# A change to a kernel

A Trainium2 kernel in Tile for eight cores. Each change is traced through the code before it is run; then its result is given, and at the end why.

## The inputs

From the reference program:

~~~python
kernel_name = 'mk_xattn_ffn_d1_seqx_r8_a82ac8'
~~~

The reference program's inputs, by name, type and shape, before any split over the cores:

~~~text
x: bfloat16 [4, 256, 512]
ctx_4096: bfloat16 [4, 1601, 512]
L0_xattn_Wq: bfloat16 [1536, 512]
L0_xattn_Wk: bfloat16 [384, 512]
L0_xattn_Wv: bfloat16 [384, 512]
L0_xattn_Wo: bfloat16 [512, 1536]
L0_ffn_W_gate: bfloat16 [512, 8]
L0_ffn_b_gate: bfloat16 [8]
L0_ffn_W_e: bfloat16 [8, 512, 512]
L0_ffn_b_e: bfloat16 [8, 512]
~~~

## The kernel

This version passes the check below.

~~~python
import concourse.bass as bass
import concourse.tile as tile
from concourse.masks import make_identity
from concourse import mybir
from concourse.libnrt import (
    TRN2_NUM_CORES_PER_NODE as NODE,
    PhysicalAddress,
    get_dma_mask_from_physical,
    logical_to_physical_core_id,
)
from concourse.kernels.custom_comms.operand import DstId, remote_transfer
BF = mybir.dt.bfloat16
F32 = mybir.dt.float32
U32 = mybir.dt.uint32
AF = mybir.ActivationFunctionType
ALU = mybir.AluOpType
ENG = mybir.EngineType
AX = mybir.AxisListType
D, S_CTX, NQ, HD = 512, 1601, 256, 96
NKEY = S_CTX + NQ
NT = 15
LAST = NKEY - 14 * 128
NE = 8
ALL = [list(range(8))]
def input_shard_spec():
    b = ("core_a", "core_b")
    return {"x": (b, None, None), "ctx_4096": (b, None, None)}
def ksz(t):
    return LAST if t == NT - 1 else 128
def kernel(tc, ins, outs):
    nc = tc.nc
    x, ctx = ins["x"], ins["ctx_4096"]
    wq, wk, wv, wo = (ins["L0_xattn_" + n] for n in ("Wq", "Wk", "Wv", "Wo"))
    wg, bg, we, be = (ins["L0_ffn_" + n] for n in ("W_gate", "b_gate", "W_e", "b_e"))
    out = outs[0]
    scale = 1.0 / (HD ** 0.5)
    with (
        tc.sbuf_pool(name="c", bufs=1) as cp,
        tc.sbuf_pool(name="w", bufs=2) as wp,
        tc.psum_pool(name="ps", bufs=1) as pp,
        tc.tile_pool(name="dr", bufs=1, space=bass.MemoryType.DRAM) as dp,
    ):
        def ps_s():
            return pp.tile([128, 2, 512], F32, name="ps_s", tag="s", bufs=3)
        def ps_m(dt=F32):
            return pp.tile([128, 2048 // mybir.dt.size(dt)], dt, name="ps_m", tag="m", bufs=2)
        ident = cp.tile([128, 128], BF, name="ident")
        make_identity(nc, ident[:])
        ones = cp.tile([1, 128], BF, name="ones")
        nc.vector.memset(ones[:], 1.0)
        nhalf = cp.tile([128, 1], F32, name="nhalf")
        nc.vector.memset(nhalf[:], -0.5)
        iota = cp.tile([128, NE], F32, name="iota")
        for e in range(NE):
            nc.gpsimd.memset(iota[:, e : e + 1], float(e))
        V = cp.tile([128, NT, 2, 98], BF, name="V")
        nc.gpsimd.memset(V[:, :, :, 96:97], 1.0)
        warm = cp.tile([1, 1], F32, name="warm")
        nc.vector.memset(warm[:], 0.0)
        nc.scalar.activation(warm[:], warm[:], AF.Exp)
        hT = cp.tile([128, 4, 1872], BF, name="hT")
        wkT = cp.tile([128, 4, 192], BF, name="wkT")
        wvT = cp.tile([128, 4, 192], BF, name="wvT")
        wqT = cp.tile([128, 2, 4, 384], BF, name="wqT")
        woT = cp.tile([128, 6, 512], BF, name="woT")
        xt = cp.tile([128, 2, 512], BF, name="xt")
        xo = cp.tile([128, 512], BF, name="xo")
        nc.scalar.dma_start(out=xt[:, 0, :], in_=x[0, 0:128, :])
        nc.scalar.dma_start(out=xt[:, 1, :], in_=x[0, 128:256, :])
        def tr_in(o, i_):
            nc.sync.dma_start_transpose(out=o, in_=i_)
        tr_in(hT[:, :, 0:512], ctx[0, 0:512, :])
        hb = nc.sync.partition_id() % 2
        hb_pe = nc.tensor.partition_id() % 2
        tr_in(wkT[:], wk[bass.ds(hb * 192, 192), :])
        tr_in(wqT[:, 0], wq[bass.ds(hb * 768, 384), :])
        tr_in(wvT[:], wv[bass.ds(hb * 192, 192), :])
        tr_in(hT[:, :, 512:1024], ctx[0, 512:1024, :])
        tr_in(wqT[:, 1], wq[bass.ds(hb * 768 + 384, 384), :])
        tr_in(hT[:, :, 1024:1600], ctx[0, 1024:1600, :])
        tr_in(woT[:], wo[:, bass.ds(hb * 768, 768)])
        wet = cp.tile([128, NE, 4, 512], BF, name="wet")
        nc.sync.dma_start(out=xo[:], in_=x[0, bass.ds(hb * 128, 128), :])
        for e in range(NE):
            nc.sync.dma_start(out=wet[:, e], in_=we[e].rearrange("(c p) h -> p c h", p=128))
        xn = cp.tile([128, 2, 512], BF, name="xn")
        xst = cp.tile([128, 2, 6], F32, name="xst")
        xmv = cp.tile([128, 2, 2], F32, name="xmv")
        xrs = cp.tile([128, 2, 2], F32, name="xrs")
        dpw = cp.tile([128, 2], F32, name="dpw")
        nc.gpsimd.memset(dpw[:], 1.0)
        nc.gpsimd.tensor_tensor(dpw[:, 1:2], dpw[:, 0:1], nhalf[:], op=ALU.pow)
        for i in range(2):
            nc.vector.bn_stats(xst[:, i, :], xt[:, i, :])
            nc.vector.bn_aggr(xmv[:, i, :], xst[:, i, :])
        nc.vector.tensor_scalar(xrs[:, 0, :], xmv[:, :, 1], 1e-5, None, op0=ALU.add)
        nc.gpsimd.tensor_tensor(xrs[:, 1, :], xrs[:, 0, :], nhalf[:].to_broadcast([128, 2]), op=ALU.pow)
        for i in range(2):
            nc.vector.tensor_scalar(xn[:, i, :], xt[:, i, :], xmv[:, i, 0:1], xrs[:, 1, i : i + 1], op0=ALU.subtract, op1=ALU.mult)
        with nc.allow_non_contiguous_dma(reason="one row"):
            nc.gpsimd.dma_start(
                out=hT[:, :, 1600:1601],
                in_=ctx[0, 1600:1601, :].rearrange("o (c p) -> p c o", p=128),
            )
        wgt = cp.tile([128, 4, NE], BF, name="wgt")
        bgt = cp.tile([1, NE], BF, name="bgt")
        bet = cp.tile([1, NE, 512], BF, name="bet")
        nc.gpsimd.dma_start(out=wgt[:], in_=wg[:, :].rearrange("(c p) e -> p c e", p=128))
        nc.gpsimd.dma_start(out=bgt[:], in_=bg[:].rearrange("(o e) -> o e", o=1))
        nc.gpsimd.dma_start(out=bet[:], in_=be[:, :].rearrange("(o e) h -> o e h", o=1))
        def ln_transpose():
            for i in range(2):
                pt = ps_m(BF)
                for c in range(4):
                    nc.tensor.transpose(pt[:, c * 128 : (c + 1) * 128], xn[:, i, c * 128 : (c + 1) * 128], ident[:])
                (nc.scalar.copy if i else nc.vector.tensor_copy)(
                    hT[:, :, S_CTX + i * 128 : S_CTX + (i + 1) * 128],
                    pt[:, 0:512].rearrange("p (c t) -> p c t", c=4),
                )
        KT = cp.tile([HD, 2, 1872], BF, name="KT")
        QT = cp.tile([HD, 2, 2, 4, 128], BF, name="QT")
        def kk(u, i):
            k0 = i * 512
            n = min(512, NKEY - k0)
            pst = ps_s()[0:HD, 0, 0:n]
            for c in range(4):
                nc.tensor.matmul(pst, wkT[:, c, u * HD : u * HD + HD], hT[:, c, k0 : k0 + n], start=(c == 0), stop=(c == 3))
            nc.vector.tensor_copy(KT[:, u, k0 : k0 + n], pst)
        def qq(u, half):
            pst = ps_s()[0:HD, 0, :]
            tok = S_CTX + 128 * (hb_pe if half else 1 - hb_pe)
            for a in range(4):
                for c in range(4):
                    nc.tensor.matmul(
                        pst[:, a * 128 : a * 128 + 128], wqT[:, u, c, a * HD : a * HD + HD], hT[:, c, bass.ds(tok, 128)],
                        start=(a == 0 and c == 0), stop=(c == 3), skip_group_check=True,
                    )
            nc.vector.tensor_copy(QT[:, u, half].rearrange("p a q -> p (a q)"), pst)
        def v_job(t, pst, col):
            n = ksz(t)
            for c in range(4):
                nc.tensor.matmul(
                    pst[0:n, col : col + 192], hT[:, c, t * 128 : t * 128 + n], wvT[:, c, :],
                    start=(c == 0 and col == 0), stop=(c == 3), skip_group_check=True,
                )
        def v_pair(r):
            pst = ps_s()[:, 0, :]
            ts_ = [t for t in (2 * r, 2 * r + 1) if t < NT]
            for k, t in enumerate(ts_):
                v_job(t, pst, k * 192)
            n = ksz(ts_[-1])
            nc.vector.tensor_copy(
                V[0:n, ts_[0] : ts_[-1] + 1, :, 0:96],
                pst[0:n, 0 : 192 * len(ts_)].rearrange("p (t u d) -> p t u d", t=len(ts_), u=2),
            )
        On = cp.tile([128, 2, 768], BF, name="On")
        OT = cp.tile([128, 2, 6, 128], BF, name="OT")
        def s_round(u, half, r):
            buf = ps_s()
            P = wp.tile([128, 2, 512], BF, name="P", tag="P", bufs=4)
            ts_ = [t for t in (2 * r, 2 * r + 1) if t < NT]
            for k, t in enumerate(ts_):
                nc.tensor.matmul(
                    buf[0 : ksz(t), k, :], KT[:, u, t * 128 : t * 128 + ksz(t)], QT[:, u, half], start=True, stop=True
                )
            n, m = ksz(ts_[-1]), len(ts_)
            nc.scalar.activation(P[0:n, 0:m, :], buf[0:n, 0:m, :], AF.Exp, scale=scale)
            return P
        def av(u, r, P, po):
            for k in range(2):
                t = 2 * r + k
                if t >= NT:
                    continue
                n = ksz(t)
                for a in range(4):
                    nc.tensor.matmul(
                        po[:, a * 97 : a * 97 + 97], P[0:n, k, a * 128 : (a + 1) * 128], V[0:n, t, u, 0:97],
                        start=(t == 0 and a == 0), stop=(t == NT - 1), skip_group_check=True,
                    )
        def o_norm_last(u, half, po):
            pv = po[:, 0:388].rearrange("p (a d) -> p a d", a=4)
            r = wp.tile([128, 4], F32, name="rl", tag="rl")
            nc.vector.reciprocal(r[:], pv[:, :, 96])
            nc.vector.tensor_tensor(
                On[:, half, u * 384 : u * 384 + 384].rearrange("p (a d) -> p a d", a=4),
                pv[:, :, 0:96], r[:].unsqueeze(2).to_broadcast([128, 4, 96]), op=ALU.mult,
            )
        def o_norm(u, half, po):
            pv = po[:, 0:388].rearrange("p (a d) -> p a d", a=4)
            l = pv[:, :, 96]
            r = wp.tile([128, 4, 3], F32, name="r", tag="r")
            nc.vector.tensor_scalar(r[:, :, 0], l, 1e-25, 1e25, op0=ALU.max, op1=ALU.min)
            nc.vector.tensor_tensor(r[:, :, 1], r[:, :, 0], l, op=ALU.is_equal)
            nc.vector.tensor_tensor(r[:, :, 0], r[:, :, 1], l, op=ALU.mult)
            nc.vector.reciprocal(r[:, :, 2], r[:, :, 0])
            nc.vector.tensor_tensor(
                On[:, half, u * 384 : u * 384 + 384].rearrange("p (a d) -> p a d", a=4),
                pv[:, :, 0:96], r[:, :, 2:3].to_broadcast([128, 4, 96]), op=ALU.mult,
            )
        def o_trans(u, half):
            pt = ps_m(BF)
            for j in range(3):
                nc.tensor.transpose(pt[:, j * 128 : (j + 1) * 128], On[:, half, u * 384 + j * 128 : u * 384 + (j + 1) * 128], ident[:])
            nc.vector.tensor_copy(OT[:, half, 3 * u : 3 * u + 3, :], pt[:, 0:384].rearrange("p (j q) -> p j q", j=3))
        def o_proj(half, py, js, first, last):
            for j in js:
                nc.tensor.matmul(py, OT[:, half, j, :], woT[:, j, :], start=(first and j == js[0]), stop=(last and j == js[-1]))
        recv = cp.tile([128, 2, 512], BF, name="recv")
        ypart = cp.tile([128, 2, 512], BF, name="ypart")
        def send(stream, shared, plan):
            with tc.collective(replica_groups=ALL, shared_outs=[shared], sems=1, stream=stream) as cc:
                for arm in tc.SwitchCoreId([ENG.Pool], n=4 * NODE):
                    phys = [logical_to_physical_core_id(lg, arm.node_id_4 & 1, trn_type="TRN2") for lg in range(NODE)]
                    me = phys.index(arm.pa.phys)
                    rank, base = me % 8, me - me % 8
                    to, src, dst, expect = plan(rank)
                    mask = get_dma_mask_from_physical(arm.pa.phys, phys[base + to])
                    pa = PhysicalAddress.from_phys(phys[base + to])
                    cc.remote_dma_fused([
                        remote_transfer(
                            dst_ids=[DstId(rid=pa.rid, pnc=pa.pnc)], dma_engine_mask=mask,
                            remote_sem=cc.sems[0].sem, src=src, dst=dst,
                        )
                    ])
                    n_inc = sum(
                        bin(get_dma_mask_from_physical(phys[base + f], arm.pa.phys)).count("1") for f in expect
                    )
                    if n_inc:
                        cc.wait_inc(cc.sems[0], n_inc, acquire=[shared])
        warm_t = cp.tile([128, 512], BF, name="warm_t")
        nc.vector.memset(warm_t[:], 0.0)
        def keep_warm(n, pst, cols=512):
            for _ in range(n):
                nc.tensor.matmul(pst[:, 0:cols], warm_t[:, 0:128], warm_t[:, 0:cols], start=True, stop=True, skip_group_check=True)
        order = tc.manual_schedule(engines={ENG.PE})
        order.__enter__()
        keep_warm(11, ps_m())
        kk(0, 0)
        ln_transpose()
        qq(0, 1)
        fill_s = {(0, r): [lambda r=r: v_pair(r + 1)] for r in range(7)}
        fill = {
            (0, 0): lambda: kk(0, 1), (0, 2): lambda: kk(0, 2), (0, 4): lambda: kk(0, 3), (0, 5): lambda: qq(0, 0),
            (1, 0): lambda: qq(1, 0), (1, 1): lambda: kk(1, 0), (1, 3): lambda: kk(1, 1), (1, 5): lambda: kk(1, 2),
            (1, 7): lambda: kk(1, 3), (2, 3): lambda: qq(1, 1),
        }
        passes = [(0, 1), (0, 0), (1, 0), (1, 1)]
        seq = [(p, i) for p in range(4) for i in range(8)]
        po = None
        late = {}
        def late_pass(p):
            u, half = passes[p]
            o_trans(u, half)
            if p == 2:
                py = ps_m()
                o_proj(half, py[:, 0:512], range(6), True, True)
                nc.vector.tensor_copy(ypart[:, 0, :], py[:, 0:512])
                nc.vector.tensor_tensor(ypart[:, 1, :], py[:, 0:512], ypart[:, 0, :], op=ALU.subtract)
                nc.gpsimd.tensor_copy(recv[:, 0, 0:1], woT[:, 5, 511:512])
                send("pair", recv[:], lambda r: (r ^ 1, ypart[:], recv[:], [r ^ 1]))
        P = {seq[0]: s_round(0, 1, 0)}
        v_pair(0)
        for k, (p, i) in enumerate(seq):
            u, half = passes[p]
            if k + 1 < len(seq):
                p2, i2 = seq[k + 1]
                P[p2, i2] = s_round(*passes[p2], i2)
            for f in fill_s.get((p, i), []):
                f()
            if i == 0:
                po = ps_m()
            if k == len(seq) - 1:
                py = [ps_s()[:, 0, 0:256], ps_m()[:, 0:256]]
                for h in range(2):
                    cs = slice(h * 256, h * 256 + 256)
                    nc.tensor.matmul(py[h], ident[:], xo[:, cs], start=True, stop=False)
                    for j in range(3):
                        nc.tensor.matmul(py[h], OT[:, 1, j, :], woT[:, j, cs], start=False, stop=False)
                    for q in range(2):
                        nc.tensor.matmul(py[h], ident[:], recv[:, q, cs], start=False, stop=False)
            av(u, i, P[p, i], po)
            if (p, i) in fill:
                fill[p, i]()
            if i == 1 and p > 0:
                late_pass(p - 1)
            if i == 7:
                (o_norm_last if p == 3 else o_norm)(u, half, po)
        x1 = cp.tile([128, 512], F32, name="x1")
        nc.gpsimd.tensor_copy(dpw[:, 1:2], recv[:, 0, 0:1])
        nc.gpsimd.tensor_tensor(dpw[:, 1:2], dpw[:, 0:1], nhalf[:], op=ALU.pow)
        xc = cp.tile([128, 512], F32, name="xc")
        xhl = cp.tile([128, 2, 512], BF, name="xhl")
        xT = cp.tile([128, 2, 4, 128], BF, name="xT")
        CH = [(0, 256, (2, 2, 2, 2)), (256, 128, (4, 4)), (384, 128, (4, 2, 2))]
        banks = [[], [], []]
        def bias(ch, tl):
            c0, w, per = CH[ch]
            k = len(banks[ch])
            e0, n = sum(per[:k]), per[k]
            banks[ch].append(tl[:, 0 : n * w])
            nc.tensor.matmul(banks[ch][k], ones[:], bet[:, e0 : e0 + n, c0 : c0 + w], start=True, stop=False)
        def ffn(ch, k):
            c0, w, per = CH[ch]
            e0, n = sum(per[:k]), per[k]
            for c in range(4):
                nc.tensor.matmul(
                    banks[ch][k], xT[:, 0, c, :], wet[:, e0 : e0 + n, c, c0 : c0 + w], start=False, stop=(c == 3),
                )
        sA, sB = ps_s(), ps_s()
        keep_warm(1, sA[:, 0, :])
        for k in range(2):
            bias(0, sA[:, k, :])
        o_trans(1, 1)
        for c0 in (0, 256):
            for j in range(3, 6):
                nc.tensor.matmul(py[c0 // 256], OT[:, 1, j, :], woT[:, j, c0 : c0 + 256], start=False, stop=(j == 5))
        st = wp.tile([128, 2, 6], F32, name="st2")
        mv = wp.tile([128, 2], F32, name="mv2")
        rs = wp.tile([128, 2], F32, name="rs2")
        for hf in range(2):
            nc.vector.bn_stats(st[:, hf, :], py[hf])
        nc.vector.bn_aggr(mv[:], st[:])
        nc.vector.tensor_scalar(rs[:, 1:2], mv[:, 1:2], 1e-5, None, op0=ALU.add)
        nc.gpsimd.tensor_tensor(rs[:, 0:1], rs[:, 1:2], nhalf[:], op=ALU.pow)
        for h in range(2):
            cs = slice(h * 256, h * 256 + 256)
            nc.vector.tensor_scalar(xc[:, cs], py[h], mv[:, 0:1], None, op0=ALU.subtract)
            nc.scalar.copy(x1[:, cs], py[h])
        keep_warm(5, sB[:, 0, :])
        for k in range(2):
            bias(0, sB[:, k, :])
        for c0 in (0, 256):
            nc.vector.tensor_scalar(xhl[:, 0, c0 : c0 + 256], xc[:, c0 : c0 + 256], rs[:, 0:1], None, op0=ALU.mult)
        def x_trans(k):
            pt = ps_m(BF)
            for c in range(4):
                nc.tensor.transpose(pt[:, c * 128 : (c + 1) * 128], xhl[:, k, c * 128 : (c + 1) * 128], ident[:])
            ptv = pt[:, 0:512].rearrange("p (c t) -> p c t", c=4)
            if k:
                nc.vector.tensor_copy(xT[:, k], ptv)
            else:
                nc.vector.tensor_copy(xT[:, k, 0:2], ptv[:, 0:2])
                nc.scalar.copy(xT[:, k, 2:4], ptv[:, 2:4])
        x_trans(0)
        nc.vector.scalar_tensor_tensor(
            xhl[:, 1, :], xc[:], rs[:, 0:1], xhl[:, 0, :], op0=ALU.mult, op1=ALU.subtract
        )
        sC = ps_s()
        for k in range(2):
            bias(1, sC[:, k, :])
        zt = {}
        def relu(ch, k):
            c0, w, per = CH[ch]
            for j in range(per[k]):
                e = sum(per[:k]) + j
                z = cp.tile([128, w], F32, name=f"z{ch}_{e}")
                zt[ch, e] = z
                nc.scalar.activation(z[:], banks[ch][k][:, j * w : (j + 1) * w], AF.Relu)
        ffn(0, 0)
        x_trans(1)
        ffn(0, 1)
        pg = ps_m()
        for k in range(2):
            for c in range(4):
                nc.tensor.matmul(pg[:, 0:NE], xT[:, k, c, :], wgt[:, c, :], start=(k == 0 and c == 0), stop=False)
        nc.tensor.matmul(pg[:, 0:NE], ones[:], bgt[:], start=False, stop=True)
        lg = cp.tile([128, NE], F32, name="lg")
        nc.vector.tensor_copy(lg[:], pg[:, 0:NE])
        mx = cp.tile([128, 8], F32, name="mx")
        ix = cp.tile([128, 8], U32, name="ix")
        ixf = cp.tile([128, 2], F32, name="ixf")
        msk = cp.tile([128, 2, NE], F32, name="msk")
        nc.vector.max(mx[:], lg[:])
        nc.vector.max_index(ix[:], mx[:], lg[:])
        nc.vector.tensor_copy(ixf[:], ix[:, 0:2])
        for k in range(2):
            nc.vector.tensor_scalar(msk[:, k, :], iota[:], ixf[:, k : k + 1], 0.5, op0=ALU.is_equal, op1=ALU.mult)
        nc.vector.tensor_tensor(msk[:, 0, :], msk[:, 0, :], msk[:, 1, :], op=ALU.add)
        for k in range(2):
            relu(0, k)
        ffn(0, 2)
        ffn(0, 3)
        for k in range(2, 4):
            relu(0, k)
        bias(2, ps_m())
        bias(2, ps_m())
        for k in range(2):
            ffn(1, k)
        for k in range(2):
            relu(1, k)
        bias(2, ps_s()[:, 0, :])
        for k in range(3):
            ffn(2, k)
            relu(2, k)
        everys = [cp.tile([128, 8, 256], BF, name=f"every{i}") for i in range(2)]
        for ev in everys:
            nc.gpsimd.memset(ev[:], 0.0)
        for ch, (c0, w, per) in enumerate(CH):
            A = cp.tile([128, w], F32, name=f"accA{ch}")
            B = cp.tile([128, w], F32, name=f"accB{ch}")
            yo = cp.tile([128, w], BF, name=f"yo{ch}")
            def add(o, e, acc):
                nc.vector.scalar_tensor_tensor(o[:], zt[ch, e][:], msk[:, 0, e : e + 1], acc, op0=ALU.mult, op1=ALU.add)
            add(A, 0, x1[:, c0 : c0 + w])
            nc.vector.tensor_scalar(B[:], zt[ch, 1][:], msk[:, 0, 1:2], None, op0=ALU.mult)
            for e in (2, 3, 4, 5):
                t = B if e % 2 else A
                add(t, e, t[:])
            nc.vector.tensor_tensor(A[:], A[:], B[:], op=ALU.add)
            add(A, 6, A[:])
            add(yo, 7, A[:])
            ev = everys[c0 // 256][:, :, c0 % 256 : c0 % 256 + w]
            nc.gpsimd.tensor_copy(ev[:, 0, 0:1], woT[:, 5, 511:512])
            send(f"out{ch}", ev, lambda r: (0, yo[:], ev[:, r, :], range(8) if r == 0 else []))
            if ch != 1:
                q0 = c0 // 256 * 256
                nc.sync.dma_start(
                    out=out[:, :, :].rearrange("b (h p) f -> p (b h) f", p=128)[:, :, q0 : q0 + 256],
                    in_=everys[c0 // 256][:],
                )
        order.__exit__(None, None, None)
~~~

## The check

Each version is built for the chip and then run in the instruction-level simulator with its race detector on. The run must end, and the outputs must be finite and agree with the reference within bounds. A version can fail by a data race, a semaphore race, a deadlock, NaN or inf, wrong values, a read of memory that it has not written, or a refusal by the build. The simulator fills memory that was never written with NaN and refuses most reads of bytes that still belong to an earlier tile. Tile gives a tile its slot at its first write; tiles of one tag take their slots in the order in which the code first writes them, while other ready work may be reordered; a deadlock over slots is found when the kernel is built. The race detector takes semaphore waits and drains, with what follows from them, as order. Queue order serves between TensorE's matmuls and transposes, except in the row-tile case below; on another engine it does not order a compute instruction's write after an earlier compute instruction's read, whatever the distance. It also counts as data races, when nothing orders them, two engines on one PSUM bank and 32-partition quadrant, reads included; two matmuls from different row tiles of one tiling mode into one bank and quadrant; and two Pool instructions in which different Q7 cores both read or both write the same 16 partitions, the cores being counted from each operand's start partition. A wait on an engine's compute instruction covers its earlier compute instructions. Most reads of SBUF or PSUM bytes last written under another tensor's name are refused, padding included.

## Change 1, to the kernel above

~~~diff
--- before.py
+++ after.py
@@ -258,13 +258,16 @@
                 nc.vector.tensor_tensor(ypart[:, 1, :], py[:, 0:512], ypart[:, 0, :], op=ALU.subtract)
                 nc.gpsimd.tensor_copy(recv[:, 0, 0:1], woT[:, 5, 511:512])
                 send("pair", recv[:], lambda r: (r ^ 1, ypart[:], recv[:], [r ^ 1]))
-        P = {seq[0]: s_round(0, 1, 0)}
+        P = {}
+        def s_next(k):
+            if k < len(seq):
+                P[seq[k]] = s_round(*passes[seq[k][0]], seq[k][1])
+        s_next(0)
         v_pair(0)
+        s_next(1)
         for k, (p, i) in enumerate(seq):
             u, half = passes[p]
-            if k + 1 < len(seq):
-                p2, i2 = seq[k + 1]
-                P[p2, i2] = s_round(*passes[p2], i2)
+            s_next(k + 2)
             for f in fill_s.get((p, i), []):
                 f()
             if i == 0:
~~~

### Trace

1. Hunk, line by line.
   - `P = {seq[0]: s_round(0, 1, 0)}` becomes `P = {}` plus a helper `s_next(k)`, which stores `P[seq[k]]`.
   - `s_next(0)`, `v_pair(0)`, `s_next(1)` now run before the loop.
   - Inside the loop, `s_next(k + 2)` replaces the guarded call for `k + 1`.
   - Touched: tag "s" (`bufs=3`, two banks each), tag "P" (`bufs=4`), and reads of `KT` and `QT`. No semaphore, shape or pool size changes.

2. Helper arithmetic. `passes[seq[k][0]]` is `(u, half)` and `seq[k][1]` is the round. `s_next(0)` gives `s_round(0, 1, 0)`, as before. `s_next(1)` gives `s_round(0, 1, 1)`. In the loop k=0 asks for 2, k=29 for 31, and k=30 and 31 ask for 32 and 33, which `if k < len(seq)` drops. All 32 entries are created once, each before its `av(u, i, P[p, i], po)`.

3. Could the deeper lead exhaust tag "P"? At loop step k, P(k+2) is allocated, and with four slots it reuses the slot of P(k-2). The last reader of P(k-2) is `av` in step k-2, already ahead on TensorE. Live tiles are k, k+1 and k+2, so three of four slots.

4. Could tag "s" lock up? First writes run: `kk(0, 0)`, `qq(0, 1)`, round 0, `v_pair(0)`, round 1, round 2, and so on. Each buffer of `kk`, `qq`, `v_pair` and `s_round` is drained by a VectorE copy or the Exp on ScalarE. Those readers need no later TensorE instruction: the Exp needs only a P slot, freed by an earlier `av`. At k=31 no s_round is made; `py` takes one "s" slot and one "m" slot as before. No cycle over slots appears.

5. Bank use: every s_round still gets its own two-bank tile from `ps_s()`, so no bank is newly shared between live tiles. 3 × 2 + 2 × 1 = 8 banks, unchanged.

6. Now the operands. Is `KT` written before each earlier read? `s_round` reads `KT[:, u, t * 128 : t * 128 + ksz(t)]` with t = 2r, 2r+1, that is columns 256r to 256r+255 for r up to 6. `kk(u, i)` writes `KT[:, u, k0 : k0 + n]` with k0 = 512i, which serves rounds 2i and 2i+1. Before the loop only `kk(0, 0)` has run: columns 0..511, rounds 0 and 1. So `s_next(0)` and `s_next(1)` read written bytes.

7. Step k=0, (p, i) = (0, 0). `s_next(2)` calls `s_round(0, 1, 2)`, whose matmuls read `KT[:, 0, 512:640]` and `KT[:, 0, 640:768]`. Their only writer is `kk(0, 1)`, held in `fill` as `(0, 0): lambda: kk(0, 1)`. It is called by `fill[p, i]()` after `av`, later in the same step. In the old order round 2 was asked for at k=1, after that fill; now the read stands one fill too early.

8. Can the scheduler repair the order? The `order` block fixes TensorE in code order, so the round 2 matmuls precede the projection matmuls of `kk(0, 1)`. Dependencies also follow the traced accesses: a read written in the code before the write makes the copy into `KT` wait for the reader. Thus those columns hold no data under any schedule. `KT` is a `bufs=1` tile, with a slot since `kk(0, 0)`, and nothing else fills columns 512..767; no memset of `KT` is printed.

9. Other trips. At k=2, `s_next(4)` reads columns 1024..1279 before `(0, 2): lambda: kk(0, 2)`: the same fault. At k=4, `s_next(6)` reads 1536..1791 before `(0, 4): lambda: kk(0, 3)`: again. Pass 1 starts at k=6, after `qq(0, 0)` at (0, 5), and its keys are complete by then. For pass 2, k=14 needs `qq(1, 0)` from (1, 0) and `kk(1, 0)` from (1, 1), both done, and the last `kk(1, 3)` sits at (1, 7), k=15, while round 6 is asked for at k=20. Pass 3 starts at k=22, after `qq(1, 1)` at (2, 3), k=19. Only pass 0 breaks.

10. Consequence and ranking. The unwritten columns are a matmul operand at k=0 and hold the simulator's NaN fill. Were that read let through, scores, Exp and P would carry NaN into `av`, a downstream form of the same fault. The earlier event, certain on every schedule, is the read of never-written `KT` columns by `s_round(0, 1, 2)`. No race or deadlock comes ahead of it. The forecast is failure by a read of unwritten memory, with NaN as the next likeliest label.

Verdict before the run: it reads memory that it has not written, or goes out of bounds (chance of passing: 2 in 100).

### Result

The version read memory that it had not written, or went out of bounds.

~~~text
concourse.bass_interp.WorkerFailure: Worker process crashed during simulation: 1 (exit code 1), 2 (exit code 1), 3 (exit code 1), 4 (exit code 1), 5 (exit code 1), 6 (exit code 1), 7 (exit code 1), 8 (exit code 1)
Worker 1 raised RuntimeError: Attempt to read data for sbuf tensor KT_181 (id: 28) accessed memory that's uninitialized
(The other workers' errors are in this exception's `raised`, and on stderr.)
~~~

## Trying a fix

Steps 7 and 9 found it: the message's uninitialized `KT_181` is `KT`, first read too early by `s_round(0, 1, 2)`. A repair must place each `kk(0, i)` before `s_next(2 * i)`; moving all three keeps the two-round lead that delaying the scores would lose.

~~~diff
--- before.py
+++ after.py
@@ -241,5 +241,5 @@
         fill_s = {(0, r): [lambda r=r: v_pair(r + 1)] for r in range(7)}
         fill = {
-            (0, 0): lambda: kk(0, 1), (0, 2): lambda: kk(0, 2), (0, 4): lambda: kk(0, 3), (0, 5): lambda: qq(0, 0),
+            (0, 1): lambda: kk(0, 2), (0, 3): lambda: kk(0, 3), (0, 5): lambda: qq(0, 0),
             (1, 0): lambda: qq(1, 0), (1, 1): lambda: kk(1, 0), (1, 3): lambda: kk(1, 1), (1, 5): lambda: kk(1, 2),
             (1, 7): lambda: kk(1, 3), (2, 3): lambda: qq(1, 1),
@@ -266,4 +266,5 @@
         v_pair(0)
         s_next(1)
+        kk(0, 1)
         for k, (p, i) in enumerate(seq):
             u, half = passes[p]
~~~

Rounds 2, 4 and 6 of pass 0 are asked for at k=0, 2 and 4; their keys now come before the loop, at k=1 and at k=3. Later passes already have their operands. Each moved `kk` needs one "s" slot, drained by VectorE without later TensorE work, and its `hT` writers stand earlier. PSUM stays at 8 banks. The remaining risk is a fault that the early stop hid. Chance of passing: 93 in 100.

The patched version passed the check.

The run confirms that the patched version passes with the two-round lead kept in every pass; the moved fills of `kk(0, 1)`, `kk(0, 2)` and `kk(0, 3)` were tested only together, and nothing was run on a chip. The patch cures the fault. It gives up only the later places of these three fills. Calling each fill ahead of `s_next(k + 2)` in its own step would be another place to mend (not run).

## Why change 1 failed

The check decides it: a matmul's read of memory that nothing has written is refused. With a lead of two, each `kk(0, i)` must still stand before `s_next(2 * i)` in TensorE's fixed order, and the change left three of them after it. Before the change the lead was one round, so round 2 was asked for at k=1, after the (0, 0) fill. By the code a chip would be harmed too: the scores would use whatever SBUF held (not run).

The trace in hindsight. Steps 6 to 9 decided it, and they hold. The result confirms step 10's ranking of an unwritten read ahead of NaN; the message gives neither the columns nor the round. It also bears out the slot arguments of steps 3 to 5: the version was built and ran in the simulator, and a deadlock over slots is found when the kernel is built. The patched version keeps the same lead of two with unchanged pools and ran, which fits them. Step 9's two further early reads, rounds 4 and 6, were not shown by the failing run; the patched version has neither.

To carry over. When a change makes a consumer run one iteration further ahead in a hand-ordered loop, list for each early read the step at which its producer is called, and check that the producer still stands before the read in the code. Only a producer that does not has to move, and being called earlier in the same step is enough.
